# A change to a kernel

A Trainium2 kernel in raw Bass for eight cores. Each change is traced through the code before it is run; then its result is given, and at the end why.

## The inputs

From the reference program:

~~~python
kernel_name = 'mk_adaln_d1_jaxref_r8_c58ec4'
~~~

The reference program's inputs, by name, type and shape, before any split over the cores:

~~~text
L0_attn_x: float32 [8, 512, 128]
L0_attn_wq: float32 [1024, 128]
L0_attn_wk: float32 [1024, 128]
L0_attn_wv: float32 [1024, 128]
L0_attn_wo: float32 [128, 1024]
L0_ffn_g_shared: float32 [128]
L0_ffn_W1_s: float32 [2, 128, 512]
L0_ffn_b1_s: float32 [2, 512]
L0_ffn_W2_s: float32 [2, 512, 128]
L0_ffn_b2_s: float32 [2, 128]
L0_ffn_g_routed: float32 [128]
L0_ffn_W1_r: float32 [8, 128, 512]
L0_ffn_b1_r: float32 [8, 512]
L0_ffn_W2_r: float32 [8, 512, 128]
L0_ffn_b2_r: float32 [8, 128]
L0_ffn_centroids: float32 [128, 8]
L0_c: float32 [8, 128]
L0_wmod: float32 [128, 768]
~~~

## The kernel

This version passes the check below. Parts that the changes do not touch are left out, as marked.

~~~python
from contextlib import ExitStack
import concourse.bass as bass
from concourse import mybir
F32 = mybir.dt.float32
F32R = mybir.dt.float32r
ACT = mybir.ActivationFunctionType
ALU = mybir.AluOpType
AX = mybir.AxisListType
CORES = 8
P = 128
SEQ, C = 512, 128
CHUNKS, DH = 16, 64
PAIRS = CHUNKS // 2
GT = SEQ // CHUNKS
NPOS = GT * CHUNKS
GROUPS = SEQ // GT
QUADS, GQ = SEQ // P, P // GT
IT = NPOS // P
KQ = GQ * IT
TILES = QUADS * KQ
E_S, E_R, HID = 2, 8, 512
E = E_S + E_R
HT = HID // P
TOPK = 2
EPS_LN = 1e-5
EPS_RMS = float(2.0 ** -23)
EULER = 2.718281828459045
RING_S, RING_T, RING_P = 3, 2, 6
RING_H, RING_G, RING_Y, RING_W = 2, 4, 5, 2
EARLY = 7
T_LAG = 5
QK_AT, V_AT, Y_AT = ((1, 3, 8, 11), (0, 3, 8, 11), (0, 3, 8, 11)), ((6, 14),) * 3, (13, 15, 15, 15)
QK_OUT, QK_LO, V_OUT = 0, 1, 0
PV_AT = (13, 13, 13, 13, 17, 17, 17, 17)
O_AT = 18
TAIL, LAST_TAIL = 32, 77
LAST_PV, LAST_O, LAST_Y = (70, 73), 73, 75
LAST = 97
HALF_SEQ = SEQ // 2
E_HALVED = 6
HALF_TWO = (0, HALF_SEQ)
UNITS = ([(e, h, t, HALF_SEQ) for t in HALF_TWO for e in range(E_HALVED) for h in range(HT)]
         + [(e, h, 0, SEQ) for e in range(E_HALVED, E - 1) for h in range(HT)]
         + [(E - 1, h, t, HALF_SEQ) for t in HALF_TWO for h in range(HT)])
NU, NA = len(UNITS), E_HALVED * HT
MOD_AT, MOD_STEP, WARM, KEEP_WARM = 2, 2, 6, 1
SPLIT_PLAN = ((9, 33), (34, 38), (39, 43), (44, 45), (46, 48), (49, 51), (52, 53), (54, 56), (68, 73), (82, 83), (84, 88))
SPLIT_SLOTS = [k for first, last in SPLIT_PLAN for k in range(first, last)]
COPY_BEHIND = (1, 2, 5)
FIRST_V_AT, X_AT, Z_AT = (2, 4), 3, 9
GAINS_AT, CENT_AT = (5, 6, 7, 8, 9, 10, 11, 12), 19
A_AT = (66, 67, 69, 70, 70, 74, 74, 77, 78, 78, 78, 79, 79, 80, 81, 81, 82, 82, 82, 82, 85, 85, 87, 89, 90, 90, 91, 91, 94, 94,
        94, 95, 96)
ROUTE_STEP = 13
W2_LAG, END = 4, 9
GATES_AT = 31
SUMS = 1 + E_R
SUM_AT = (34, 48, 51, 52, 53, 56, 63, 65, 69, 74)
BACK_AT = 70
def end_of(n):
    e = min(n + 1, E - 1)
    return max(u for u in range(NU) if UNITS[u][0] == e and (n != SUMS - 1 or UNITS[u][2] == 0))
def sum_of(e):
    return max(0, e - E_S + 1)
def chain(eng, sem):
    seen = [0]
    def link(ins):
        seen[0] += 1
        ins.then_inc(sem, 1)
        eng.wait_ge(sem, seen[0])
    return link
def program(nc, dram):
    with ExitStack() as ctx:
        sem = lambda name: ctx.enter_context(nc.semaphore(name))
        sb = lambda name, shape, dt=F32: ctx.enter_context(nc.sbuf_tensor("t_" + name, shape, dt))
        psum = lambda name: ctx.enter_context(nc.psum_tensor(name, [P, 512], F32))
# ... lines 77 to 91 left out
        Q, KH, KL = (sb(name, [P, 2, GQ, NPOS], F32R) for name in ("Q", "KH", "KL"))
        V = sb("V", [P, 2, GQ, IT, DH])
        prob = sb("prob", [P, RING_P, NPOS])
        PT = sb("PT", [P, GQ, IT, NPOS])
        O = sb("O", [P, PAIRS, P])
# ... lines 97 to 105 left out
        gates = nc.dram_tensor("gates", (E_R, SEQ), F32, kind="Internal").ap()
        GH, GL = KH[:, 1], KL[:, 1]
        acc = PT[:, 3, 3, :]
        def part(n):
            return PT[:, n // IT, n % IT, :]
        w_late = (Q[:, 0], KH[:, 0], KL[:, 0])
        W_PARTS = ("w1H", "w1L", "w2H", "w2L")
        def weights(name, e):
            return w_early[name][:, e, :] if e < EARLY else w_late[e - EARLY][:, W_PARTS.index(name), :]
        bank_s = [psum("bank_s%d" % i) for i in range(RING_S)]
        bank_t = [psum("bank_t%d" % i) for i in range(RING_T)]
        bank_o, bank_qkv, bank_yu = psum("bank_o"), psum("bank_qkv"), psum("bank_yu")
        VW = IT * DH
        ps_y, ps_u = bank_yu[:, 0:C], bank_yu[:, C:2 * C]
        first_k, first_q = (bank_s[0], bank_s[1], bank_s[2], bank_qkv), (bank_yu, bank_o)
        first_v = (bank_t[1][:, 0:VW], bank_t[1][:, VW:2 * VW], bank_o[:, 0:VW], bank_o[:, VW:2 * VW])
        ps_mod, ps_modT, ps_z = bank_yu, bank_t[1][:, 0:2 * P], (bank_t[0], bank_t[0], bank_o, bank_o)
        bank_h, bank_y = (bank_s[0], bank_s[1]), (bank_t[0], bank_t[1], bank_o, bank_s[2], bank_qkv)
        bank_x, bank_back = bank_yu, (bank_yu, bank_t[0])
        c_loaded, small_loaded = sem("c_loaded"), sem("small_loaded")
        wmod_loaded = [sem("wmod_loaded%d" % i) for i in range(2)]
        x_loaded = [sem("x_loaded%d" % q) for q in range(QUADS)]
        wk_loaded = [sem("wk_loaded%d" % i) for i in range(2)]
        wq_loaded, hq_ready, wv_loaded, wo_loaded = sem("wq_loaded"), sem("hq_ready"), sem("wv_loaded"), sem("wo_loaded")
        expert_loaded = [sem("expert_loaded%d" % i) for i in range(RING_W)]
        const_ready, zero_ready, exp_c, silu_ready, modT_done, modT_ready, mod_done, mod_out, wo_ready = map(sem, (
            "const_ready", "zero_ready", "exp_c", "silu_ready", "modT_done", "modT_ready", "mod_done", "mod_out", "wo_ready"))
        mv_ready, rstd_ready, z_ready, zT_done, h_ready = map(sem, (
            "mv_ready", "rstd_ready", "z_ready", "zT_done", "h_ready"))
        first_k_done, qk_done, part_hi, part_lo, k_copied, v_done, first_v_ready, v_ready = map(sem, (
            "first_k_done", "qk_done", "part_hi", "part_lo", "k_copied", "v_done", "first_v_ready", "v_ready"))
        s_done, max_done, exp_done, rden_done, p_scaled, t_done, t_out, pv_done, o_dve, o_act, y_done = map(sem, (
            "s_done", "max_done", "exp_done", "rden_done", "p_scaled", "t_done", "t_out", "pv_done", "o_dve", "o_act",
            "y_done"))
        x_new, mv2_ready, rstd2_ready, u_ready, ms_ready, rr_ready, un_ready, x_out = map(sem, (
            "x_new", "mv2_ready", "rstd2_ready", "u_ready", "ms_ready", "rr_ready", "un_ready", "x_out"))
        unT_done, un_hi, un_lo, logit_done, logit_out, score_exp, cent_ready = map(sem, (
            "unT_done", "un_hi", "un_lo", "logit_done", "logit_out", "score_exp", "cent_ready"))
        w_split, h_done, g_ready, g_hi, g_lo, w2_done, y_gated, acc_done = map(sem, (
            "w_split", "h_done", "g_ready", "g_hi", "g_lo", "w2_done", "y_gated", "acc_done"))
        gate_ready, gT_done, gT_out, gate_out, back_done, res_ready, stored = map(sem, (
            "gate_ready", "gT_done", "gT_out", "gate_out", "back_done", "res_ready", "stored"))
        gates_stored, gate_loaded = sem("gates_stored"), [sem("gate_loaded%d" % i) for i in range(2)]
        dve_chain, pool_chain = sem("dve_chain"), sem("pool_chain")
        HALF = (slice(0, DH), slice(DH, P))
        def wait(eng, s, count):
            if count > 0:
                eng.wait_ge(s, count)
        def by_group(rows, bank):
            return bank[rows, :].rearrange("p (c g t) -> p c g t", c=4, g=GQ)
        def into_groups(buf, rows, par, half, odd):
            v = buf[rows, par, :, :].rearrange("p g (c o t) -> p o c g t", o=2, t=GT)
            return v[:, odd, 4 * half:4 * half + 4]
        def o_half(m, p, odd):
            slot = (2 * p + m) % GQ
            return (O[HALF[odd], :, slot * GT:(slot + 1) * GT],
                    bank_o[HALF[m], :].rearrange("p (c o t) -> p o c t", o=2, t=GT)[:, odd])
        def qk_bank(quad, f):
            return first_q[f - 2] if quad == 0 else bank_qkv
        def v_bank(quad, slot):
            return first_v[slot] if quad == 0 else bank_qkv[:, slot % 2 * VW:(slot % 2 + 1) * VW]
        def tail_quad(k, offset):
            if k == LAST_TAIL + offset:
                return QUADS - 1
            q, r = divmod(k - TAIL - offset, KQ)
            return q if r == 0 and 0 <= q < QUADS - 1 else None
        def out_pair(k):
            if k == LAST_O:
                return GROUPS // 2 - 1
            p, r = divmod(k - O_AT, 8)
            return p if r == 0 and 0 <= p < GROUPS // 2 - 1 else None
        def units_at(k):
            return [u for u, at in enumerate(A_AT) if at == k]
        def y_bank(s, t0):
            return bank_y[(s + (s == SUMS - 1 and t0 > 0)) % RING_Y]
        def g_buffer(u):
            return prob[:, (TILES + u % RING_G) % RING_P, 0:UNITS[u][3]]
        LATE_UNITS = range(len(A_AT), NU + END)
        def pe_qk(pe, quad, f):
            w, half = (wk, wq)[f // 2], f % 2
            if quad == 0:
                pe.wait_ge(wq_loaded, 16)
            else:
                if quad > 1 or f > 1:
                    pe.wait_ge(v_ready, GQ * (quad - 1) + f - f % 2)
                if f % 2:
                    pe.wait_ge(part_lo, 2 * (4 * quad + f))
            pe.wait_ge(*((h_ready, quad + 1) if f < 2 else (hq_ready, quad + 1)))
            for c in range(4):
                pair = 4 * half + c
                mm = pe.matmul(qk_bank(quad, f)[:, c * P:(c + 1) * P], w[:, pair * P:(pair + 1) * P], (hT, hTq)[f // 2][:, quad, :],
                               start=True, stop=True)
            mm.then_inc(qk_done, 1)
        def pe_first_k(pe, n):
            half, odd = divmod(n, 2)
            if odd == 0:
                pe.wait_ge(wk_loaded[half], 16)
            pe.wait_ge(h_ready, 1)
            for c in range(4):
                chunk = 2 * (4 * half + c) + odd
                for m in range(2):
                    mm = pe.matmul(first_k[n][HALF[m], c * P:(c + 1) * P], wk[:, chunk * DH:(chunk + 1) * DH],
                                   hT[:, 0, :], start=True, stop=True, tile_position=(0, m * DH))
            mm.then_inc(first_k_done, 1)
        def pe_v(pe, quad, slot):
            if quad == 0 and slot == 0:
                pe.wait_ge(wv_loaded, 16)
            if quad == 0 and slot == 2:
                pe.wait_ge(part_lo, 8)
            if quad and slot % 2 == 0:
                pe.wait_ge(part_lo, 2 * (4 * quad + slot) + 4)
            rows = wv[:].rearrange("p (a c d) -> p c a d", c=4, d=DH)
            for c in range(4):
                mm = pe.matmul(v_bank(quad, slot)[c * GT:(c + 1) * GT, :], hT[:, quad, slot * GT:(slot + 1) * GT],
                               rows[:, c], start=True, stop=True, tile_position=(0, c * GT))
            mm.then_inc(v_done, 1)
        def pe_score(pe, k):
            if k < TILES:
                quad, kq = divmod(k, KQ)
                par, slot, i = quad % 2, kq // IT, k % IT
                if k == 0:
                    pe.wait_ge(part_lo, 6)
                if k == 2:
                    pe.wait_ge(part_lo, 8)
                if quad and kq == 0:
                    pe.wait_ge(part_lo, 8 * (quad + 1))
                    pe.wait_ge(k_copied, 64 * quad)
                wait(pe, exp_done, k - RING_S + 1)
                for part in (KH, KL):
                    mm = pe.matmul(bank_s[k % RING_S][:], Q[:, par, slot, i * P:(i + 1) * P], part[:, par, slot, :],
                                   start=(part is KH), stop=(part is KL))
                mm.then_inc(s_done, 1)
        def pe_turn(pe, k):
            kt = k - T_LAG
            if 0 <= kt < TILES:
                if kt == 0:
                    pe.wait_ge(h_ready, 2)
                if kt == 1:
                    pe.wait_ge(first_v_ready, 2)
                pe.wait_ge(p_scaled, kt + 1)
                wait(pe, t_out, kt - RING_T + 1)
                for a in range(IT):
                    mm = pe.transpose(bank_t[kt % RING_T][:, a * P:(a + 1) * P],
                                      prob[:, kt % RING_P, a * P:(a + 1) * P], ident[:])
                mm.then_inc(t_done, 1)
        def pe_values(pe, k):
            quad, kq = divmod(k, KQ)
            if quad + 1 < QUADS and kq in V_AT[quad]:
                for slot in range(2):
                    pe_v(pe, quad + 1, 2 * V_AT[quad].index(kq) + slot)
        def pe_products(pe, k):
            for j, at in enumerate(PV_AT):
                p, r = divmod(k - at, 8)
                if r == 0 and 0 <= p < GROUPS // 2 - 1:
                    pe_pv(pe, p, j)
                if k == LAST_PV[j // IT]:
                    pe_pv(pe, GROUPS // 2 - 1, j)
        def pe_project(pe, k):
            quad, kq = divmod(k, KQ)
            if quad + 1 < QUADS and kq in QK_AT[quad]:
                pe_qk(pe, quad + 1, QK_AT[quad].index(kq))
        def pe_out(pe, k):
            quad, kq = k // KQ - 1, k % KQ
            last = k == LAST_Y
            if last:
                quad = QUADS - 1
            elif not (kq in Y_AT and 0 <= quad < QUADS - 1):
                return
            if last or kq == Y_AT[0]:
                pe.wait_ge(o_dve, 4 * (quad + 1))
# ... lines 276 to 284 left out
        def pe_tail(pe, k):
# ... lines 286 to 291 left out
            if quad is not None:
                if quad == 0:
                    pe.wait_ge(cent_ready, 1)
                pe.wait_ge(un_lo, quad + 1)
                cols = slice(quad * P, (quad + 1) * P)
                for n, (un, ce) in enumerate(((unH, centH), (unL, centH), (unH, centL))):
                    mm = pe.matmul(ps_u[:, 0:E_R], un[:, cols], ce[:], start=(n == 0), stop=(n == 2),
                                   skip_group_check=True)
                mm.then_inc(logit_done, 1)
        def pe_slot(pe, k):
            pe_values(pe, k)
            pe_score(pe, k)
            pe_turn(pe, k)
            pe_out(pe, k)
            pe_project(pe, k)
            pe_products(pe, k)
            pe_tail(pe, k)
            for u in units_at(k):
                pe_unit(pe, u)
        def pe_pv(pe, p, j):
            half, a = divmod(j, IT)
            cols = slice(half * NPOS // 2, (half + 1) * NPOS // 2)
            if a == 0:
                pe.wait_ge(t_out, 8 * p + IT + 2 * (half + 1))
            if j == 0:
                pe.wait_ge(*((v_ready, 2 * p + 2 - GQ) if p > 1 else (first_v_ready, GQ)))
                pe.wait_ge(h_ready, QUADS)
                wait(pe, o_dve, 2 * p)
                wait(pe, o_act, 2 * p)
            for m in range(2):
                g = 2 * p + m
                mm = pe.matmul(bank_o[HALF[m], cols], V[:, (g // GQ) % 2, g % GQ, a, :], PT[:, g % GQ, a, cols],
                               start=(a == 0), stop=(a == IT - 1), tile_position=(0, m * DH), skip_group_check=True)
            if j == 7:
                mm.then_inc(pv_done, 1)
        def pe_unit(pe, u):
# ... lines 328 to 347 left out
            if 0 <= v < NU:
                e, h, t0, n = UNITS[v]
                s = sum_of(e)
                first = h == 0 and (s or e == 0)
                closes = h == HT - 1 and (s or e == E_S - 1)
                if v == 0:
                    pe.wait_ge(t_out, TILES)
                if first and s == 2 and t0 == 0:
                    pe.wait_ge(o_act, 2 * (GROUPS // 2))
                    pe.wait_ge(o_dve, 2 * (GROUPS // 2))
                if first and t0 == 0:
                    wait(pe, y_gated, s - RING_Y + 1)
                elif first and s == SUMS - 1:
                    wait(pe, y_gated, s - RING_Y + 2)
                if h == 0:
                    pe.wait_ge(w_split, 2 * e + 2)
                pe.wait_ge(g_lo, v + 1)
                for n_pass, (w, g) in enumerate((("w2H", GH), ("w2H", GL), ("w2L", GH))):
                    mm = pe.matmul(y_bank(s, t0)[:, t0:t0 + n], weights(w, e)[:, h * P:(h + 1) * P],
                                   g[:, v % RING_G, 0:n], start=bool(first and n_pass == 0),
                                   stop=bool(closes and n_pass == 2), skip_group_check=True)
                mm.then_inc(w2_done, 1)
        def back_at(q):
            return bank_back[q // 2][:, q % 2 * P:(q % 2 + 1) * P]
        def pe_back(pe, half):
            if half == 0:
                pe.wait_ge(gT_out, 1)
                pe.wait_ge(acc_done, E_R - 2)
                pe.wait_ge(y_gated, SUMS - 1)
            for n, rows in enumerate((acc, part(SUMS - 2), part(SUMS - 1))):
                if n == 2:
                    pe.wait_ge(y_gated, SUMS + half)
                for q in range(2 * half, 2 * half + 2):
                    mm = pe.matmul(back_at(q), rows[:, q * P:(q + 1) * P], ident[:], start=(n == 0 and q % 2 == 0),
                                   stop=(n == 2), is_transpose=True, skip_group_check=True)
            mm.then_inc(back_done, 1)
        def act_qk(act, quad, f):
            for odd in range(2):
                act.wait_ge(qk_done, 4 * quad + f - 1)
                act.activation(into_groups((KH, Q)[f // 2], HALF[0], quad % 2, f % 2, odd),
                               by_group(HALF[odd], qk_bank(quad, f)), ACT.Copy).then_inc(part_hi, 1)
        def act_score(act, k):
            if k < TILES:
                act.wait_ge(max_done, k + 1)
                wait(act, t_done, k - RING_P + 1)
                r = k % RING_P
                act.activation(prob[:, r, :], bank_s[k % RING_S][:], ACT.Exp, bias=nmax[:, r:r + 1],
                               accum_out=den[:, r:r + 1]).then_inc(exp_done, 1)
        def act_project(act, k):
            quad, kq = divmod(k - QK_OUT, KQ)
            if 0 <= quad and quad + 1 < QUADS and kq in QK_AT[quad]:
                act_qk(act, quad + 1, QK_AT[quad].index(kq))
        def act_turn(act, k):
            kt = k - T_LAG
            if 0 <= kt < TILES:
                g, i = divmod(kt, IT)
                act.wait_ge(t_done, kt + 1)
                if i == 0:
                    wait(act, pv_done, g // 2 - 1)
                act.activation(PT[:, g % GQ, :, i * P:(i + 1) * P],
                               bank_t[kt % RING_T][:].rearrange("p (a q) -> p a q", a=IT), ACT.Copy).then_inc(t_out, 1)
        def act_out(act, k):
            p = out_pair(k)
            if p is not None:
                act.wait_ge(pv_done, p + 1)
                wait(act, y_done, p // 2)
                for odd in range(2):
                    o, sums = o_half(1, p, odd)
                    act.activation(o, sums, ACT.Copy).then_inc(o_act, 1)
        def act_first_k(act, n):
            act.wait_ge(first_k_done, n + 1)
            act.activation(into_groups(KH, slice(0, P), 0, *divmod(n, 2)), by_group(slice(0, P), first_k[n]), ACT.Copy
                           ).then_inc(part_hi, 1)
        def act_first_v(act, slot):
            act.wait_ge(v_done, slot - slot % 2 + 2)
            act.activation(V[:, 0, slot, :, :], v_bank(0, slot).rearrange("p (a d) -> p a d", d=DH), ACT.Copy
                           ).then_inc(first_v_ready, 1)
        def act_slot(act, k):
            act_out(act, k)
            act_turn(act, k)
            act_project(act, k)
            act_score(act, k)
            quad = tail_quad(k, 3)
            if quad is not None:
                act.wait_ge(u_ready, quad + 1)
                act.activation(sq[:], uq[:], ACT.Square, accum_out=ms[:]).then_inc(ms_ready, 1)
            quad = tail_quad(k, 7)
            if quad is not None:
                act.wait_ge(unT_done, quad + 1)
                act.activation(unH[:, quad * P:(quad + 1) * P], ps_u, ACT.Copy).then_inc(un_hi, 1)
            if k == TILES + 1:
                act.preload_act_table_set("gelu_and_others")
            for u in units_at(k):
                act_unit(act, u)
        def act_unit(act, u):
# ... lines 443 to 447 left out
                wait(act, g_lo, u - RING_G + 1)
                b = e * HT + h
                act.activation(g_buffer(u), bank_h[u % RING_H][:, 0:n], ACT.Gelu, bias=b1[:, b:b + 1]
                               ).then_inc(g_ready, 1)
            v = u - 1
            if 0 <= v < NU:
                n = UNITS[v][3]
                if v == 0:
                    act.wait_ge(s_done, TILES)
                wait(act, w2_done, v - RING_G + 1)
                act.wait_ge(g_ready, v + 1)
                act.activation(GH[:, v % RING_G, 0:n], g_buffer(v), ACT.Copy).then_inc(g_hi, 1)
            if u == GATES_AT + 1:
                act.wait_ge(gT_done, 1)
                act.activation(gT[0:E_R, :], bank_x[0:E_R, :], ACT.Copy).then_inc(gT_out, 1)
        def dve_qk(dve, quad, f, odd):
            dve.wait_ge(part_hi, 2 * (4 * quad + f) + odd + 1)
            hi, lo = ((KH, KL), (Q, Q))[f // 2]
            dve.tensor_tensor(into_groups(lo, HALF[f // 2], quad % 2, f % 2, odd), by_group(HALF[odd], qk_bank(quad, f)),
                              into_groups(hi, HALF[0], quad % 2, f % 2, odd), ALU.subtract).then_inc(part_lo, 1)
        def dve_first_k(dve, n):
            dve.wait_ge(part_hi, n + 1)
            dve.tensor_tensor(into_groups(KL, slice(0, P), 0, *divmod(n, 2)), by_group(slice(0, P), first_k[n]),
                              into_groups(KH, slice(0, P), 0, *divmod(n, 2)), ALU.subtract).then_inc(part_lo, 1)
        def dve_v(dve, quad, slot):
            dve.wait_ge(v_done, GQ * quad + slot - slot % 2 + 2)
            wait(dve, pv_done, 2 * (quad - 2) + slot // 2 + 1)
            dve.tensor_copy(V[:, quad % 2, slot, :, :], v_bank(quad, slot).rearrange("p (a d) -> p a d", d=DH)
                            ).then_inc(v_ready, 1)
        def dve_slot(dve, link, k):
            p = out_pair(k)
            if p is not None:
                dve.wait_ge(pv_done, p + 1)
                wait(dve, y_done, p // 2)
                for odd in range(2):
                    o, sums = o_half(0, p, odd)
                    dve.tensor_copy(o, sums).then_inc(o_dve, 1)
            if k < TILES:
                r = k % RING_P
                dve.wait_ge(s_done, k + 1)
                dve.tensor_reduce(nmax[:, r:r + 1], bank_s[k % RING_S][:], AX.X, ALU.max, negate=True
                                  ).then_inc(max_done, 1)
            quad, kq = divmod(k - V_OUT, KQ)
            if 0 <= quad and quad + 1 < QUADS and kq in V_AT[quad]:
                for slot in range(2):
                    dve_v(dve, quad + 1, 2 * V_AT[quad].index(kq) + slot)
            quad, kq = divmod(k - QK_LO, KQ)
            if 0 <= quad and quad + 1 < QUADS and kq in QK_AT[quad]:
                for odd in range(2):
                    dve_qk(dve, quad + 1, QK_AT[quad].index(kq), odd)
            if 1 <= k <= TILES:
                r = (k - 1) % RING_P
                dve.wait_ge(exp_done, k)
                dve.reciprocal(rden[:, r:r + 1], den[:, r:r + 1]).then_inc(rden_done, 1)
            dve_tail(dve, link, k)
            for u in units_at(k):
                dve_unit(dve, u)
        def dve_tail(dve, link, k):
# ... lines 506 to 514 left out
            if quad is not None:
                dve.wait_ge(rstd2_ready, quad + 1)
                link(dve.tensor_scalar(uq[:], xq[:], mv2[:, 0:1], rstd2[:], ALU.subtract, ALU.mult))
                link(dve.tensor_tensor(uq[:], uq[:], mod[:, 2, :], ALU.mult))
                dve.tensor_tensor(uq[:], uq[:], mod[:, 1, :], ALU.add).then_inc(u_ready, 1)
# ... lines 520 to 525 left out
            if quad is not None:
                cols = slice(quad * P, (quad + 1) * P)
                dve.wait_ge(un_hi, quad + 1)
                dve.tensor_tensor(unL[:, cols], ps_u, unH[:, cols], ALU.subtract).then_inc(un_lo, 1)
            quad = tail_quad(k, 10)
            if quad is not None:
# ... lines 532 to 559 left out
        def dve_unit(dve, u):
            v = u - 1
            if 0 <= v < NU:
                n = UNITS[v][3]
                dve.wait_ge(g_hi, v + 1)
                dve.tensor_tensor(GL[:, v % RING_G, 0:n], g_buffer(v), GH[:, v % RING_G, 0:n], ALU.subtract
                                  ).then_inc(g_lo, 1)
            if u in SUM_AT:
                n = SUM_AT.index(u)
                s, cols = min(n, SUMS - 1), slice(0, SEQ)
                if n >= SUMS - 1:
                    cols = slice((n - SUMS + 1) * HALF_SEQ, (n - SUMS + 2) * HALF_SEQ)
                dve.wait_ge(w2_done, end_of(n) + 1)
                out, y = part(s)[:, cols], y_bank(s, cols.start)[:, cols]
# ... lines 574 to 580 left out
        def dve_back(dve, half):
            quads = slice(2 * half, 2 * half + 2)
            dve.wait_ge(back_done, half + 1)
            dve.tensor_tensor(x[:, quads, :], bank_back[half][:, 0:HALF_SEQ].rearrange("p (q c) -> p q c", c=C),
                              x[:, quads, :], ALU.add).then_inc(res_ready, 1)
# ... lines 586 to 608 left out
        def split_step(pool, i):
            e, step = divmod(i, 5)
            w1, w2 = raw[:, e % RING_W, 0, :], raw[:, e % RING_W, 1, :]
            if e == EARLY and step == 0:
                pool.wait_ge(s_done, (QUADS - 1) * KQ)
            if step == 0:
# ... lines 615 to 619 left out
            if step == 2:
                pool.tensor_tensor(weights("w1L", e), w1, weights("w1H", e), ALU.subtract).then_inc(w_split, 1)
            if step == 3:
                split_link(pool.tensor_scalar(weights("w2H", e), w2, 1.0, 0.0, ALU.mult, ALU.add))
            if step == 4:
                pool.tensor_tensor(weights("w2L", e), w2, weights("w2H", e), ALU.subtract).then_inc(w_split, 1)
        pool_links = []
        def split_link(ins):
            pool_links[0](ins)
# ... lines 629 to 653 left out
        def load_expert(eng, e):
            w1, w2, i = ("w1s", "w2s", e) if e < E_S else ("w1r", "w2r", e - E_S)
            done = expert_loaded[e % RING_W]
            eng.dma_start(raw[:, e % RING_W, 0, :], dram[w1][i]).then_inc(done, 16)
            eng.dma_start(raw[:, e % RING_W, 1, :].rearrange("p (h c) -> p h c", h=HT),
                          dram[w2][i].rearrange("(h p) c -> p h c", p=P)).then_inc(done, 16)
        def copy_keys(sp, quad):
            for half in range(2):
                for buf, ready in ((KH, part_hi), (KL, part_lo)):
                    sp.wait_ge(ready, 2 * (4 * quad + half) + 2)
                    cols = slice(8 * half * GT, 8 * (half + 1) * GT)
                    sp.dma_start(buf[HALF[1], quad % 2, :, cols].bitcast(F32),
                                 buf[HALF[0], quad % 2, :, cols].bitcast(F32)).then_inc(k_copied, 16)
        block = ctx.enter_context(nc.Block())
        @block.sync
        def _(sp):
            xr = dram["x"].rearrange("(q p) c -> p q c", p=P)
            sp.dma_start(x[:, 0, :], xr[:, 0, :]).then_inc(x_loaded[0], 16)
            for i in range(2):
                cols = slice(i * 4 * P, (i + 1) * 4 * P)
                sp.dma_start(wk[:, cols], dram["wkT"][:, cols]).then_inc(wk_loaded[i], 16)
            sp.dma_start(wq[:], dram["wqT"]).then_inc(wq_loaded, 16)
# ... lines 676 to 695 left out
            for i in range(2):
                half = slice(i * QUADS // 2, (i + 1) * QUADS // 2)
                sp.wait_ge(res_ready, i + 1)
                sp.dma_start(out[:, half, :], x[:, half, :]).then_inc(stored, 16)
            sp.wait_ge(stored, 32)
        @block.tensor
        def _(pe):
# ... lines 703 to 714 left out
                pe.matmul(bank_s[0][:, 0:P], uq[:], uq[:], start=True, stop=True)
            for n in range(4):
                pe_first_k(pe, n)
            for f in range(2, 4):
                pe_qk(pe, 0, f)
            pe.wait_ge(z_ready, 2)
            pe.transpose(ps_z[1][:, P:2 * P], hT[:, 1, :], ident[:]).then_inc(zT_done, 1)
            for k in range(LAST):
                pe_slot(pe, k)
                if k == Z_AT:
                    pe.wait_ge(z_ready, QUADS)
                    pe.wait_ge(first_v_ready, GQ)
                    for q in range(2, QUADS):
                        mm = pe.transpose(ps_z[q][:, q * P:(q + 1) * P], hT[:, q, :], ident[:])
                    mm.then_inc(zT_done, 1)
                if k in FIRST_V_AT:
                    for slot in range(2):
                        pe_v(pe, 0, 2 * FIRST_V_AT.index(k) + slot)
                if k == MOD_AT:
                    pe.wait_ge(wmod_loaded[1], 16)
                    pe.matmul(ps_mod[:], scB[:], wmod[:, 2 * C:6 * C], start=True, stop=True).then_inc(mod_done, 1)
                if k == MOD_AT + MOD_STEP:
                    pe.wait_ge(mod_out, 1)
                    pe.matmul(ps_mod[:, 0:1], wmod[:, 5 * C:6 * C], scB[:, 0:1], start=True, stop=True).then_inc(mod_done, 1)
            for u in LATE_UNITS:
                if u == BACK_AT:
                    pe_back(pe, 0)
                pe_unit(pe, u)
            pe_back(pe, 1)
        @block.scalar
        def _(act):
            act.preload_act_table_set("exp_and_others")
            act.dma_start(cT[:], dram["cT"]).then_inc(c_loaded, 16)
            act.dma_start(wmod[:, 0:2 * C], dram["wmod"][:, 0:2 * C]).then_inc(wmod_loaded[0], 16)
            act.wait_ge(c_loaded, 16)
            act.activation(ec[:], cT[:], ACT.Exp, scale=-1.0).then_inc(exp_c, 1)
            act.wait_ge(modT_ready, 1)
            def modulated(q):
                act.wait_ge(zT_done, min(q, 2) + 1)
                act.activation(hT[:, q, :], ps_z[q][:, q * P:(q + 1) * P], ACT.Identity, scale=modT[:, 1:2],
                               bias=modT[:, 0:1]).then_inc(h_ready, 1)
            modulated(0)
            for n in range(4):
                act_first_k(act, n)
            for f in range(2, 4):
                act_qk(act, 0, f)
            modulated(1)
            for k in range(LAST):
                act_slot(act, k)
                if k in FIRST_V_AT:
                    for slot in range(2):
                        act_first_v(act, 2 * FIRST_V_AT.index(k) + slot)
                if k == Z_AT:
                    for q in range(2, QUADS):
                        modulated(q)
                if k == MOD_AT:
                    act.wait_ge(mod_done, 1)
                    act.activation(mod[:].rearrange("p k c -> p (k c)"), ps_mod[:], ACT.Copy).then_inc(mod_out, 1)
                if k == MOD_AT + MOD_STEP:
                    act.wait_ge(mod_done, 2)
                    act.activation(modT[:, 2:3], ps_mod[:, 0:1], ACT.Copy).then_inc(mod_out, 1)
            for u in LATE_UNITS:
                act_unit(act, u)
        @block.vector
        def _(dve):
            link = chain(dve, dve_chain)
            def statistics(q):
                dve.wait_ge(x_loaded[q], 16)
                wait(dve, mv_ready, q)
                link(dve.bn_stats(stats[:], x[:, q, :]))
                dve.bn_aggr(mv[:, q, :], stats[:]).then_inc(mv_ready, 1)
            dve.memset(uq[:], 0.0).then_inc(zero_ready, 1)
            statistics(0)
            dve.wait_ge(exp_c, 1)
            link(dve.tensor_scalar(ec[:], ec[:], 1.0, None, ALU.add))
            link(dve.reciprocal(ec[:], ec[:]))
            dve.tensor_tensor(scB[:], ec[:].to_broadcast([P, P]), cT[:].to_broadcast([P, P]), ALU.mult
                              ).then_inc(silu_ready, 1)
            dve.wait_ge(rstd_ready, 1)
            dve.tensor_scalar(hT[:, 0, :], x[:, 0, :], mv[:, 0, 0:1], rstd[:, 0:1], ALU.subtract, ALU.mult
                              ).then_inc(z_ready, 1)
            dve.wait_ge(modT_done, 1)
            dve.tensor_copy(modT[:, 0:1], ps_modT[:, 0:1])
            dve.tensor_scalar(modT[:, 1:2], ps_modT[:, P:P + 1], 1.0, None, ALU.add).then_inc(modT_ready, 1)
            dve_first_k(dve, 0)
            dve_first_k(dve, 1)
            statistics(1)
            dve_first_k(dve, 2)
            dve_first_k(dve, 3)
            for f in range(2, 4):
                for odd in range(2):
                    dve_qk(dve, 0, f, odd)
            for k in range(LAST):
                dve_slot(dve, link, k)
                if k == X_AT:
                    for q in range(2, QUADS):
                        statistics(q)
                if k == CENT_AT:
                    dve.wait_ge(small_loaded, 64)
                    link(dve.tensor_copy(centH[:], cent[:]))
                    dve.tensor_tensor(centL[:], cent[:], centH[:], ALU.subtract).then_inc(cent_ready, 1)
                    dve.tensor_tensor(b2s[:], b2T[:, 0:1], b2T[:, 1:2], ALU.add)
            for u in LATE_UNITS:
                if u == BACK_AT:
                    dve_back(dve, 0)
                dve_unit(dve, u)
            dve_back(dve, 1)
        @block.gpsimd
        def _(pool):
            link = chain(pool, pool_chain)
            pool_links.append(link)
            link(pool.memset(ident[:], 0.0))
            pool.affine_select(out=ident[:], in_=ident[:], compare_op=ALU.not_equal, fill=1.0, base=0,
                               pattern=[[-1, P]], channel_multiplier=1).then_inc(const_ready, 1)
            link(pool.memset(minus_half[:], -0.5))
            def scaled(q):
                pool.wait_ge(h_ready, q + 1)
                pool.tensor_scalar(hTq[:, q, :], hT[:, q, :], float(DH) ** -0.5, 1.0, ALU.mult, ALU.mult
                                   ).then_inc(hq_ready, 1)
            def deviation(q):
                pool.wait_ge(mv_ready, q + 1)
                link(pool.tensor_scalar(rstd[:, q:q + 1], mv[:, q, 1:2], EPS_LN, 1.0, ALU.add, ALU.mult))
                return pool.tensor_tensor(rstd[:, q:q + 1], rstd[:, q:q + 1], minus_half[:], ALU.pow)
            def normalized(q):
                link(deviation(q))
                pool.tensor_scalar(hT[:, q, :], x[:, q, :], mv[:, q, 0:1], rstd[:, q:q + 1], ALU.subtract, ALU.mult
                                   ).then_inc(z_ready, 1)
            deviation(0).then_inc(rstd_ready, 1)
# ... lines 843 to 849 left out
            for k in range(LAST):
                pool_slot(pool, k)
                if k in GAINS_AT:
                    pool_gains(pool, link, GAINS_AT.index(k))
                if k == X_AT:
                    for q in range(2, QUADS):
                        normalized(q)
                if k == Z_AT + 1:
                    for q in range(2, QUADS):
                        scaled(q)
# ... lines 860 to 867 left out
def kernel(L0_attn_x, L0_attn_wq, L0_attn_wk, L0_attn_wv, L0_attn_wo, L0_ffn_g_shared, L0_ffn_W1_s, L0_ffn_b1_s,
# ... lines 869 to 883 left out
    shared = {k + "_dram": np.ascontiguousarray(v) for k, v in shared.items()}
    rows, cond = a(L0_attn_x), a(L0_c)
    maps = [dict(shared, x_dram=np.ascontiguousarray(rows[b]), cT_dram=np.ascontiguousarray(cond[b:b + 1].T))
            for b in range(CORES)]
    nc = bacc.Bacc("TRN2", target_bir_lowering=False, num_devices=1)
    dram = {k[:-5]: nc.dram_tensor(k, v.shape, F32, kind="ExternalInput").ap() for k, v in maps[0].items()}
    dram["out"] = nc.dram_tensor("out_dram", (SEQ, C), F32, kind="ExternalOutput").ap()
    program(nc, dram)
    r = run_bass_kernel_spmd(nc, maps, core_ids=list(range(CORES)))
    return np.stack([r.results[b]["out_dram"] for b in range(CORES)])
~~~

## The check

Each version is built for the chip and then run in the instruction-level simulator with its race detector on. The run must end, and the outputs must be finite and agree with the reference within bounds. A version can fail by a data race, a semaphore race, a deadlock, NaN or inf, wrong values, a read of memory that it has not written, or a refusal by the build. The simulator fills memory that was never written with NaN and refuses most reads of bytes that still belong to an earlier tile.

## Change 1, to the kernel above

~~~diff
--- before.py
+++ after.py
@@ -47,7 +47,7 @@
 SPLIT_PLAN = ((9, 33), (34, 38), (39, 43), (44, 45), (46, 48), (49, 51), (52, 53), (54, 56), (68, 73), (82, 83), (84, 88))
 SPLIT_SLOTS = [k for first, last in SPLIT_PLAN for k in range(first, last)]
 COPY_BEHIND = (1, 2, 5)
-FIRST_V_AT, X_AT, Z_AT = (2, 4), 3, 9
+FIRST_V_AT, REST_AT, X_AT, Z_AT = (2, 4), 0, 3, 9
 GAINS_AT, CENT_AT = (5, 6, 7, 8, 9, 10, 11, 12), 19
 A_AT = (66, 67, 69, 70, 70, 74, 74, 77, 78, 78, 78, 79, 79, 80, 81, 81, 82, 82, 82, 82, 85, 85, 87, 89, 90, 90, 91, 91, 94, 94,
         94, 95, 96)
@@ -132,8 +132,8 @@
             "const_ready", "zero_ready", "exp_c", "silu_ready", "modT_done", "modT_ready", "mod_done", "mod_out", "wo_ready"))
         mv_ready, rstd_ready, z_ready, zT_done, h_ready = map(sem, (
             "mv_ready", "rstd_ready", "z_ready", "zT_done", "h_ready"))
-        first_k_done, qk_done, part_hi, part_lo, k_copied, v_done, first_v_ready, v_ready = map(sem, (
-            "first_k_done", "qk_done", "part_hi", "part_lo", "k_copied", "v_done", "first_v_ready", "v_ready"))
+        first_k_done, first_hi, first_lo, qk_done, part_hi, part_lo, k_copied, v_done, first_v_ready, v_ready = map(sem, (
+            "first_k_done", "first_hi", "first_lo", "qk_done", "part_hi", "part_lo", "k_copied", "v_done", "first_v_ready", "v_ready"))
         s_done, max_done, exp_done, rden_done, p_scaled, t_done, t_out, pv_done, o_dve, o_act, y_done = map(sem, (
             "s_done", "max_done", "exp_done", "rden_done", "p_scaled", "t_done", "t_out", "pv_done", "o_dve", "o_act",
             "y_done"))
@@ -148,6 +148,7 @@
         gates_stored, gate_loaded = sem("gates_stored"), [sem("gate_loaded%d" % i) for i in range(2)]
         dve_chain, pool_chain = sem("dve_chain"), sem("pool_chain")
         HALF = (slice(0, DH), slice(DH, P))
+        ALL, FIRST, REST = slice(0, GQ), slice(0, 1), slice(1, GQ)
         def wait(eng, s, count):
             if count > 0:
                 eng.wait_ge(s, count)
@@ -186,6 +187,8 @@
             if quad == 0:
                 pe.wait_ge(wq_loaded, 16)
             else:
+                if quad == 1 and f == 0:
+                    pe.wait_ge(part_lo, 4)
                 if quad > 1 or f > 1:
                     pe.wait_ge(v_ready, GQ * (quad - 1) + f - f % 2)
                 if f % 2:
@@ -224,8 +227,11 @@
                 quad, kq = divmod(k, KQ)
                 par, slot, i = quad % 2, kq // IT, k % IT
                 if k == 0:
-                    pe.wait_ge(part_lo, 6)
+                    pe.wait_ge(part_lo, 3)
+                    pe.wait_ge(first_lo, 3)
                 if k == 2:
+                    pe.wait_ge(first_lo, 5)
+                if k == IT:
                     pe.wait_ge(part_lo, 8)
                 if quad and kq == 0:
                     pe.wait_ge(part_lo, 8 * (quad + 1))
@@ -414,10 +420,19 @@
                 for odd in range(2):
                     o, sums = o_half(1, p, odd)
                     act.activation(o, sums, ACT.Copy).then_inc(o_act, 1)
-        def act_first_k(act, n):
+        def first_key(buf, n, share):
+            return into_groups(buf, slice(0, P), 0, *divmod(n, 2))[:, :, share, :]
+        def first_query(rows, f, odd, share):
+            return into_groups(Q, rows, 0, f % 2, odd)[:, :, share, :]
+        def act_first_k(act, n, share, done):
             act.wait_ge(first_k_done, n + 1)
-            act.activation(into_groups(KH, slice(0, P), 0, *divmod(n, 2)), by_group(slice(0, P), first_k[n]), ACT.Copy
-                           ).then_inc(part_hi, 1)
+            act.activation(first_key(KH, n, share), by_group(slice(0, P), first_k[n])[:, :, share, :], ACT.Copy
+                           ).then_inc(done, 1)
+        def act_first_q(act, f, share, done):
+            act.wait_ge(qk_done, f - 1)
+            for odd in range(2):
+                act.activation(first_query(HALF[0], f, odd, share), by_group(HALF[odd], first_q[f - 2])[:, :, share, :],
+                               ACT.Copy).then_inc(done, 1)
         def act_first_v(act, slot):
             act.wait_ge(v_done, slot - slot % 2 + 2)
             act.activation(V[:, 0, slot, :, :], v_bank(0, slot).rearrange("p (a d) -> p a d", d=DH), ACT.Copy
@@ -465,10 +480,14 @@
             hi, lo = ((KH, KL), (Q, Q))[f // 2]
             dve.tensor_tensor(into_groups(lo, HALF[f // 2], quad % 2, f % 2, odd), by_group(HALF[odd], qk_bank(quad, f)),
                               into_groups(hi, HALF[0], quad % 2, f % 2, odd), ALU.subtract).then_inc(part_lo, 1)
-        def dve_first_k(dve, n):
-            dve.wait_ge(part_hi, n + 1)
-            dve.tensor_tensor(into_groups(KL, slice(0, P), 0, *divmod(n, 2)), by_group(slice(0, P), first_k[n]),
-                              into_groups(KH, slice(0, P), 0, *divmod(n, 2)), ALU.subtract).then_inc(part_lo, 1)
+        def dve_first_k(dve, n, share, ready, count, done):
+            dve.wait_ge(ready, count)
+            dve.tensor_tensor(first_key(KL, n, share), by_group(slice(0, P), first_k[n])[:, :, share, :],
+                              first_key(KH, n, share), ALU.subtract).then_inc(done, 1)
+        def dve_first_q(dve, f, odd, share, ready, count, done):
+            dve.wait_ge(ready, count)
+            dve.tensor_tensor(first_query(HALF[1], f, odd, share), by_group(HALF[odd], first_q[f - 2])[:, :, share, :],
+                              first_query(HALF[0], f, odd, share), ALU.subtract).then_inc(done, 1)
         def dve_v(dve, quad, slot):
             dve.wait_ge(v_done, GQ * quad + slot - slot % 2 + 2)
             wait(dve, pv_done, 2 * (quad - 2) + slot // 2 + 1)
@@ -732,6 +751,7 @@
                         pe_v(pe, 0, 2 * FIRST_V_AT.index(k) + slot)
                 if k == MOD_AT:
                     pe.wait_ge(wmod_loaded[1], 16)
+                    pe.wait_ge(part_lo, 6)
                     pe.matmul(ps_mod[:], scB[:], wmod[:, 2 * C:6 * C], start=True, stop=True).then_inc(mod_done, 1)
                 if k == MOD_AT + MOD_STEP:
                     pe.wait_ge(mod_out, 1)
@@ -754,10 +774,16 @@
                 act.activation(hT[:, q, :], ps_z[q][:, q * P:(q + 1) * P], ACT.Identity, scale=modT[:, 1:2],
                                bias=modT[:, 0:1]).then_inc(h_ready, 1)
             modulated(0)
-            for n in range(4):
-                act_first_k(act, n)
+            for n in range(3):
+                act_first_k(act, n, ALL, part_hi)
+            act_first_k(act, 3, FIRST, first_hi)
             for f in range(2, 4):
-                act_qk(act, 0, f)
+                act_first_q(act, f, FIRST, first_hi)
+            act.wait_ge(first_lo, 1)
+            act_first_k(act, 3, REST, part_hi)
+            for f in range(2, 4):
+                act.wait_ge(first_lo, 2 * f - 1)
+                act_first_q(act, f, REST, part_hi)
             modulated(1)
             for k in range(LAST):
                 act_slot(act, k)
@@ -796,16 +822,22 @@
             dve.wait_ge(modT_done, 1)
             dve.tensor_copy(modT[:, 0:1], ps_modT[:, 0:1])
             dve.tensor_scalar(modT[:, 1:2], ps_modT[:, P:P + 1], 1.0, None, ALU.add).then_inc(modT_ready, 1)
-            dve_first_k(dve, 0)
-            dve_first_k(dve, 1)
+            for n in range(3):
+                dve_first_k(dve, n, ALL, part_hi, n + 1, part_lo)
+            dve_first_k(dve, 3, FIRST, first_hi, 1, first_lo)
+            for odd in range(2):
+                dve_first_q(dve, 2, odd, FIRST, first_hi, 2 + odd, first_lo)
             statistics(1)
-            dve_first_k(dve, 2)
-            dve_first_k(dve, 3)
-            for f in range(2, 4):
-                for odd in range(2):
-                    dve_qk(dve, 0, f, odd)
+            for odd in range(2):
+                dve_first_q(dve, 3, odd, FIRST, first_hi, 4 + odd, first_lo)
             for k in range(LAST):
                 dve_slot(dve, link, k)
+                if k == REST_AT:
+                    dve_first_k(dve, 3, REST, part_hi, 4, part_lo)
+                if k in (REST_AT, REST_AT + 1):
+                    for odd in range(2):
+                        f = 2 + k - REST_AT
+                        dve_first_q(dve, f, odd, REST, part_hi, 5 + 2 * (f - 2) + odd, part_lo)
                 if k == X_AT:
                     for q in range(2, QUADS):
                         statistics(q)
~~~

### Trace

1. The diff, in order.
- Constants: `REST_AT = 0`.
- Semaphores: `first_hi` and `first_lo` added.
- Slices over the group axis: `ALL` = 0:4, `FIRST` = 0:1, `REST` = 1:4.
- `pe_qk`: quad 1, f 0 gains `part_lo` >= 4 before writing `bank_qkv`.
- `pe_score`: k=0 waits `part_lo` 3 and `first_lo` 3; k=2 waits `first_lo` 5; k=4 waits `part_lo` 8.
- ACT helpers: `first_key`, `first_query`, `act_first_k` with a share, `act_first_q`.
- DVE helpers: `dve_first_k` and `dve_first_q` with share and counts.
- PE loop: `part_lo` 6 before the `ps_mod` matmul (`bank_yu`).
- ACT preamble: FIRST shares, then REST shares behind `first_lo`.
- DVE preamble: FIRST shares, with `statistics(1)` moved; REST shares run after slots 0 and 1.

2. Shapes. `into_groups` returns `p c g t` with c=4, g=4, t=32, and `by_group` returns the same four dims. `[:, :, share, :]` cuts g in both: [p,4,1,32] or [p,4,3,32]. Group g starts at element 512*g of a parity, so FIRST is elements 0..511 and REST is 512..2047. Rows are unchanged from the old whole operations. The subtraction has one PSUM input and one SBUF input, which keeps within the rule of at most one PSUM tensor input on VectorE. Output dtypes are as before.

3. ACT counts. `part_hi`: n=0,1,2 give 3; k3 REST gives 4; f=2 REST gives 5,6; f=3 REST gives 7,8. `first_hi`: k3 gives 1, f=2 gives 2,3, f=3 gives 4,5. The quad 0 total is still 8, so `act_qk(act, 1, 0)` makes 9,10, which is what `dve_qk` awaits with `2 * (4 * quad + f) + odd + 1`.

4. DVE counts. `part_lo`: 1,2,3 from ALL; `first_lo`: 1, then 2,3, then 4,5. After slot 0: k3 REST waits `part_hi` 4 and gives `part_lo` 4; f=2 REST waits 5,6 and gives 5,6. After slot 1, f=3 waits `5 + 2 * (f - 2) + odd` = 7,8 and gives 7,8. `dve_qk` for quad 1, f 0 sits in slot 2 (`QK_LO` = 1, `QK_AT[0][0]` = 1), giving 9,10. Could 9 be counted before 8? The REST work of slot 1 precedes slot 2 in program order on the strict FIFO VectorE, so later thresholds keep their meaning. Each semaphore here has one incrementing engine.

5. Do scores read only finished data? k=0..3 have slot 0 and read all 512 columns of KH and KL for group 0: n=0,1,2 by `part_lo` 3, n=3 by `first_lo` 1. Q columns 0..255 (k=0,1) come from f=2, complete at `first_lo` 3. Columns 256..511 (k=2,3) come from f=3, complete at 5, which k=2 awaits. The ACT hi rows are covered transitively, since each DVE subtraction first waited for its `part_hi` or `first_hi`. k=4 moves to slot 1 and waits `part_lo` 8. For k=5 to 15 that wait already stands. For k=16, `part_lo` 16 is awaited as before.

6. Can REST writes overlap the reads of k=0..3? ACT and DVE write elements 512..2047 of parity 0; PE reads 0..511. They are disjoint in Q, KH and KL. The quad 1 projections go to parity 1.

7. Score banks. k=0,1,2 write `bank_s[0..2]`, which held `first_k[0..2]`. `part_lo` 3 shows that DVE finished all three, and each of those waited for ACT. k=3 returns to `bank_s[0]` under `exp_done` 1. No gap.

8. `bank_qkv` holds `first_k[3]`. The old k=0 wait of `part_lo` 6 covered it; now it is read until k3 REST. The next PE writer is `pe_qk(pe, 1, 0)` in slot 1, because kq=1 is the first entry of `QK_AT[0]`. Its new `pe.wait_ge(part_lo, 4)` covers the DVE read and, through `part_hi` 4, the ACT read. Values begin at k=6, later.

9. `bank_yu` held f=2. The removed `part_lo` 6 also protected it from `ps_mod` at k=2. The added `pe.wait_ge(part_lo, 6)` directly before that matmul replaces it. The second mod matmul waits for `mod_out` 1.

10. `bank_o` held f=3. Its next writer is `pe_v` slot 2 at k=4, behind `part_lo` 8, both in the new score wait and in `pe_v` itself. `bank_t[1]` at k=2 formerly carried `ps_modT`; `pe_first_k` waits `h_ready` 1, and ACT reached that after `modT_ready`. No dependence on the removed wait.

11. ACT against DVE in one PSUM bank × quadrant. The Trainium skill's PSUM page says reads against reads collide too. ACT's k3 REST waits `first_lo` 1, so DVE has left `bank_qkv`. ACT's f=2 REST waits 3 and its f=3 REST waits 5 (`2 * f - 1`), so DVE's FIRST reads are over. DVE's REST reads wait on `part_hi`. While DVE reads odd 0 (partitions 0..63), ACT may read odd 1 (64..127): different quadrants. During DVE's k3 REST, could ACT enter `bank_qkv` through `act_qk(act, 1, 0)`? That needs `qk_done` 3, hence the PE write behind `part_lo` 4. During DVE's f=3 REST, ACT next uses `bank_o` for `act_first_v` slot 2, behind `v_done` from a PE write after `part_lo` 8. The mod copy of `bank_yu` waits `mod_done`.

12. A correction to step 11: `act_qk` waits `4 * quad + f - 1` = 3 for quad 1, f 0. Quad 0 gives `qk_done` 2, so the third increment is exactly that projection; the argument holds.

13. Deadlock? ACT issues all FIRST work before waiting on `first_lo`. DVE needs only `part_hi` 3 and `first_hi` up to 5, plus `x_loaded[1]` and `mv_ready` 1 in `statistics(1)`. The latter lets gpsimd normalise quad 1, PE pass `z_ready` 2 and transpose. PE score 0 needs `part_lo` 3 and `first_lo` 3, both before DVE's slot 0 wait for `s_done` 1. ACT's REST ends without needing any score; then `modulated(1)`. PE's `part_lo` 4 in slot 1 follows score 0 and score 1, while DVE needs only `s_done` 1 for it. PE's `part_lo` 6 at k=2 comes from the same DVE place. DVE slot 1 needs `exp_done` 1, from ACT slot 0 after `max_done` 1. `part_lo` 8 follows slot 1. At k=3, `part_lo` 10 needs DVE slot 2, which needs `s_done` 3, issued in slot 2. No cycle.

14. Names: `first_query` uses `Q` and `into_groups`; `first_q` is the bank pair; `act_qk` and `dve_qk` remain for quads 1..3. Two more semaphores are a small growth. Lines of `pool_slot`, `pe_out`, `pe_tail` and the PE preamble are left out, so any reliance there on the old wait cannot be judged.

15. Weighing. Each use of the old waits has a replacement on printed lines. The riskiest new access is the late DVE read of `bank_qkv` for k3 REST against PE's quad 1 projection in slot 1; `pe.wait_ge(part_lo, 4)` closes it. The forecast is that the version passes.

Verdict before the run: it passes the check (chance of passing: 88 in 100).

### Result

The version passed the check.

## Why change 1 passed

A near version failed with a data race:

~~~text
PsumBankConflict: PSUM bank conflict (core 0): Activation READ(bank_qkv) and the earlier DVE READ(bank_qkv) both use PSUM bank 6, partitions 0-31, and nothing orders them: the earlier instruction is DVE instruction #13 and engine Activation is only synchronized with DVE instructions through #9.
Prior Instruction I-2706 : DVE TensorTensor wait:S[first_hi]>=1 out=[dt.float32r@t_KL_set+288:[[4096, 128], [64, 4], [1, 32]]] in=[dt.float32@bank_qkv_set:[[512, 128], [128, 4], [1, 32]], dt.float32r@t_KH_set+288:[[4096, 128], [64, 4], [1, 32]]] op=AluOpType.subtract  update:S[first_lo]++1
[cut]
~~~

From that version to this one:

~~~diff
--- before.py
+++ after.py
@@ -780,7 +780,9 @@
             for f in range(2, 4):
                 act_first_q(act, f, FIRST, first_hi)
+            act.wait_ge(first_lo, 1)
             act_first_k(act, 3, REST, part_hi)
-            act_first_q(act, 2, REST, part_hi)
-            act_first_q(act, 3, REST, part_hi)
+            for f in range(2, 4):
+                act.wait_ge(first_lo, 2 * f - 1)
+                act_first_q(act, f, REST, part_hi)
             modulated(1)
             for k in range(LAST):
~~~

The place most easily broken is the split of the quad 0 reads of three PSUM banks (`first_k[3]` and the two query banks) into `FIRST` and `REST`. Both engines now visit `bank_qkv`, `bank_yu` and `bank_o` twice. While DVE subtracts the `FIRST` share, ACT could already be copying the `REST` share of the same bank and partitions. The columns are disjoint, but the Trainium skill's PSUM page forbids two engines on one bank × quadrant at once, read against read included.

The passing version puts `act.wait_ge(first_lo, 1)` before ACT's `REST` copy of `first_k[3]`, and `act.wait_ge(first_lo, 2 * f - 1)` (3, then 5) before the query copies. Those counts are reached only after DVE's `FIRST` reads of the bank concerned.

The near version lacked all three waits. Its message names I-2706, the DVE subtraction that waits `first_hi` >= 1 and reads `bank_qkv`, against an Activation read of `bank_qkv`, likely `act_first_k(act, 3, REST, part_hi)`. Activation was synchronized only through DVE #9, and the subtraction is #13. The same gap on `bank_yu` and `bank_o` is likely from the code, but no message names it.

Against later PE writes, `part_lo` 4 guards `bank_qkv`, `part_lo` 6 guards `bank_yu` and `part_lo` 8 guards `bank_o`.

The trace in hindsight. The forecast was right. Step 11 decided it: it asked about read against read in one bank × quadrant and closed it with `first_lo` 1, 3 and 5, exactly the waits that the near version lacked. Step 8 named the PE write into `bank_qkv` and `part_lo` 4; step 15 ranked that access as riskiest, while the near run exposed the ACT and DVE pair, which the trace had also closed. Step 14 rested on left-out lines (`pool_slot`, `pe_out`, `pe_tail`, the PE preamble); the pass settles for the simulator that none of them relied on the old wait in a way its check reports. It settles nothing about the chip.

To carry over. When a PSUM bank's evacuation is split into shares so that two engines alternate on one bank × quadrant, check that each engine's second share waits for the other's first read of that bank × quadrant, since disjoint columns and read-only access do not avoid a collision.
